# A change to a kernel

A Trainium2 kernel in raw Bass. Each change is traced through the code before it is run; then its result is given, and at the end why.

## The inputs

From the reference program:

~~~python
kernel_name = 'mk_decoder_preln_d1_seqx_r8_863f4c'
~~~

The reference program's inputs, by name, type and shape:

~~~text
x: float32 [64, 64, 128]
ctx_1024: float32 [64, 64, 128]
L0_attn_W_in: float32 [256, 128]
L0_attn_b_in: float32 [256]
L0_attn_W_s: float32 [128, 128]
L0_attn_b_s: float32 [128]
L0_attn_W_o: float32 [128, 128]
L0_attn_b_o: float32 [128]
L0_ffn_router_w: float32 [7, 128]
L0_ffn_routing_bias: float32 [7]
L0_ffn_sw1: float32 [352, 128]
L0_ffn_sw2: float32 [128, 352]
L0_ffn_sw3: float32 [352, 128]
L0_ffn_ew1: float32 [7, 352, 128]
L0_ffn_ew2: float32 [7, 128, 352]
L0_ffn_ew3: float32 [7, 352, 128]
~~~

## The kernel

This version passes the check below. Parts that the changes do not touch are left out, as marked.

~~~python
from contextlib import ExitStack
import numpy as np
import concourse.bass as bass
from concourse import mybir
F32 = mybir.dt.float32
F32R = mybir.dt.float32r
BF16 = mybir.dt.bfloat16
I32 = mybir.dt.int32
U32 = mybir.dt.uint32
ALU = mybir.AluOpType
ACT = mybir.ActivationFunctionType
AX_X = mybir.AxisListType.X
P = 128
NSEQ, T, D = 64, 64, 128
TOK = NSEQ * T
NT = TOK // P
CT = 4
NC = NT // CT
CW = CT * P
NE = 7
SH = NE
HID = 352
KC = 3
KW = [128, 128, HID - 256]
NS = (TOK - NE) // P + NE
NB4 = (NS + 2) // 4
ROW = D + 2
GT = 8
NG = NT // GT
CAP = TOK + P
TABLE = NE * CAP + (NS - NT) * P
EPS = 1e-5
BIG = 1e30
class Track:
    def __init__(self, sem):
        self.sem, self.n = sem, 0
    def __call__(self, ins, by=1):
        self.n += by
        ins.then_inc(self.sem, by)
        return (self.sem, self.n)
def after(eng, *marks):
    for m in marks:
        if m is not None:
            eng.wait_ge(m[0], m[1])
def program(nc, x, ctx, ctxT, w_gT, w_v, b_in, w_sT, b_s, w_oT, b_o, router, r_bias, w13, w2, out):
    pe, dve, act, pool, sp = nc.tensor, nc.vector, nc.scalar, nc.gpsimd, nc.sync
    stack = ExitStack()
    with stack:
        def sem(name):
            return stack.enter_context(nc.semaphore(name))
        def sb(name, shape, dt=F32, at=stack, side=None):
            return at.enter_context(nc.sbuf_tensor(name, shape, dt, side=side))
        pe_done, dve_done, act_done, pool_done = (Track(sem(n)) for n in ("pe_done", "dve_done", "act_done", "pool_done"))
        bank = [stack.enter_context(nc.psum_tensor(f"bank{i}", [P, 512], F32)) for i in range(8)]
        def load(eng, dst, src, name):
            s = sem(name)
            eng.dma_start(dst, src).then_inc(s, 16)
            return (s, 16)
        def rows(ap):
            return ap.rearrange("b t d -> (b t) d").rearrange("(n p) d -> p n d", p=P)
        dist = nc.dram_tensor("dist", [NSEQ, T, T], F32, kind="Internal").ap()
        routed = nc.dram_tensor("routed", [TABLE, ROW], F32, kind="Internal").ap()
# ... lines 63 to 69 left out
        ident = sb("ident", [P, P])
# ... lines 71 to 76 left out
        BNR = 4
# ... lines 78 to 84 left out
        def fetch_table(func):
            act_done(act.activation(scratch[:, :], ident[0:1, 0:1], func))
            after(act, (act_done.sem, act_done.n))
# ... lines 88 to 90 left out
        m_ident = pool_done(pool.affine_select(out=ident[:, :], in_=ident[:, :], compare_op=ALU.not_equal, fill=1.0,
                                               base=0, pattern=[[-1, P]], channel_multiplier=1))
# ... lines 93 to 116 left out
        fill = sb("fill", [P, ROW])
        Q = NSEQ
        HT2 = T // 2
        RR = 4
        near = sb("near", [P, HT2, T], at=early, side="right")
        dd = sb("dd", [P, HT2, T], at=early, side="right")
        R = sb("R", [P, RR, T + 1])
        even = sb("even", [P, T], BF16)
        odd = sb("odd", [P, T], BF16)
        W = sb("W", [P, HT2 + 1])
# ... lines 127 to 137 left out
        def moments(k, c, src_ready):
            g = len(bn_read) % BNR
            after(dve, src_ready, bn_read[-BNR] if len(bn_read) >= BNR else None)
            marks = [dve_done(dve.bn_stats(bn[:, g, t, :], xr[:, c * CT + t, :])) for t in range(CT)]
            for t in range(CT):
                after(dve, marks[t])
                m = dve_done(dve.bn_aggr(mvs[:, k, c * CT + t, :], bn[:, g, t, :]))
            bn_read.append(m)
            return m
        def rstd_of(k, c, m):
            s = slice(c * CT, (c + 1) * CT)
            after(dve, m)
            m = dve_done(dve.tensor_scalar(ve[:, k, s], mvs[:, k, s, 1], EPS, None, ALU.add))
            after(pool, m, m_half)
            return pool_done(pool.tensor_tensor(rstds[:, k, s], ve[:, k, s], half[:, s], ALU.pow))
        def ln_stats(k, c, src_ready):
            return rstd_of(k, c, moments(k, c, src_ready))
        def normalise(k, n, dst):
            return dve_done(dve.tensor_scalar(dst, xr[:, n, :], mvs[:, k, n, 0:1], rstds[:, k, n:n + 1], ALU.subtract, ALU.mult))
        with ExitStack() as st:
# ... lines 158 to 162 left out
            bias = sb("bias", [P, 6], at=st)
            bo = sb("bo", [P, D], at=st)
            bo_hi = sb("bo_hi", [P, D], F32R, at=st)
            bo_lo = sb("bo_lo", [P, D], at=st)
            bo_2 = sb("bo_2", [P, D], F32R, at=st)
            one = sb("one", [P, P], at=st)
            one_r = sb("one_r", [P, P], F32R, at=st)
            pick = sb("pick", [P, 2, CT, P], at=st)
            pick_r = sb("pick_r", [P, 2, CT, P], F32R, at=st)
            cT = sb("cT", [P, TOK], at=st)
            sq = sb("sq", [P, 2, CT, D], at=st)
            norms = sb("norms", [P, NC, 2, CT], at=st)
            shift1 = sb("shift1", [P, 2, CT], at=st)
            halves = sb("halves", [P, 2, P], F32R, at=st)
            normT = sb("normT", [P, 2, P], F32R, at=st)
            xn = sb("xn", [P, 2, CT, D], at=st)
            xnT = sb("xnT", [P, 2, CW], at=st)
            keep = sb("keep", [P, 2, CW], at=st)
# ... lines 181 to 183 left out
            sn = sb("sn", [P, 2, CT, D], at=st)
            sT = sb("sT", [P, 2, CW], at=st)
            d2 = sb("d2", [P, 2, CT, T], at=early, side="right")
# ... lines 187 to 199 left out
            m_rt = load(sp, rt[:, :], router, "rt_in")
            m_w13 = {e: load(sp, w13_sb[:, e, :] if e < NE else w13_sh[:, :], w13[:, e, :], f"w13_in{e}") for e in range(NE, -1, -1)}
            m_w2 = {e: load(sp, w2_sb[:, e, :, :], w2[:, e, :, :], f"w2_in{e}") for e in range(NE, -1, -1)}
            m = pool_done(pool.memset(one[:, :], 1.0))
            after(pool, m)
            m_one = pool_done(pool.affine_select(out=one[:, :], in_=one[:, :], compare_op=ALU.is_ge, fill=0.0,
                                                 base=1, pattern=[[0, P]], channel_multiplier=-1))
            m_sel = pool_done(pool.memset(pick[:, :, :, :], 0.0))
            X_T, Z, SV, OUT, S_T, NORM, AB = bank[0:7]
            after(act, m_ident)
            fetch_table(ACT.Sigmoid)
            def keep_warm(count):
                for _ in range(count):
                    pe_done(pe.matmul(bank[7][:, :], warm[:, 0:P], warm[:, :], start=True, stop=True))
            after(pe, m_warm)
            keep_warm(14)
# ... lines 216 to 222 left out
            def fold_biases():
                after(act, m_w[3], m_w[4])
                act_done(act.mul(bias[:, 3:4], bias[:, 0:1], -1.0))
                m_nb = act_done(act.mul(bias[:, 4:5], bias[:, 2:3], -1.0))
                after(act, m_bin, m_nb)
                return act_done(act.activation(bias[:, 5:6], NORM[:, 0:1], ACT.Identity, bias=bias[:, 4:5], scale=-1.0))
            hist = {}
            s_dist = [sem("dist_even"), sem("dist_odd")]
            s_near = sem("near_in")
            dist_rows = dist.rearrange("k i j -> (k i) j").rearrange("(n p) j -> p n j", p=P)
            SC = NSEQ // NC
            def fetch_distances(c):
                sp.wait_ge(s_dist[c % 2], (c // 2 + 1) * 16)
                for u in range(2):
                    sp.dma_start(near[u * Q + c * SC:u * Q + (c + 1) * SC, :, :],
                                 dist[c * SC:(c + 1) * SC, u * HT2:(u + 1) * HT2, :]).then_inc(s_near, 16)
            def old(name, c):
                return hist.get((name, c))
            def mark(name, c, m):
                hist[(name, c)] = m
                return m
            def need(name, c):
                assert c < 0 or (name, c) in hist, (name, c)
                return hist.get((name, c))
            def span(c):
                return slice(c * CT, (c + 1) * CT)
            def stats_in(c):
                mark("mom0", c, moments(0, c, x_in[c]))
            def variance_in(c):
                mark("rstd", c, rstd_of(0, c, need("mom0", c)))
            def normed_in(c, ahead=None):
                b, s = c % 2, span(c)
                after(dve, need("rstd", c), need("xnT", c - 2), need("xadd", c - 2))
                for t in range(CT):
                    m_xn = normalise(0, c * CT + t, xn[:, b, t, :])
                    if t == 0 and ahead is not None:
                        variance_in(ahead)
                after(pe, m_xn, m_ident, need("xnT", c - 1))
                for t in range(CT):
                    m_t = pe_done(pe.transpose(X_T[:, t * P:(t + 1) * P], xn[:, b, t, :], ident[:, :]))
                after(pool, m_xn)
                mark("xadd", c, pool_done(pool.tensor_tensor(xr[:, s, :], xr[:, s, :], xn[:, b, :, :], ALU.add)))
                after(act, m_t, need("SVp", c - 2))
                mark("xnT", c, act_done(act.copy(xnT[:, b, :], X_T[:, :])))
            def gates_of(c):
                b = c % 2
                after(pe, need("xnT", c), m_w[0], need("keep", c - 1))
                mark("Zp", c, pe_done(pe.matmul(Z[:, :], w_g[:, :], xnT[:, b, :], start=True, stop=True)))
                after(pe, m_fold, need("tanh", c - 1))
                mark("SVp", c, pe_done(pe.matmul(SV[:, :], w_sv[:, :], xnT[:, b, :], start=True, stop=True)))
            def squash(c):
                b = c % 2
                after(act, need("Zp", c), need("scan", c - 2), m_bias)
                mark("keep", c, act_done(act.activation(keep[:, b, :], Z[:, :], ACT.Sigmoid, bias=bias[:, 3:4], scale=-1.0)))
                after(act, need("SVp", c))
                mark("tanh", c, act_done(act.activation(sv[:, b, :], SV[:, :], ACT.Tanh, bias=bias[:, 5:6], scale=-1.0)))
            def squares(c):
                b = c % 2
                after(act, cn_in[c], need("sq", c - 2))
                for t in range(CT):
                    m = act_done(act.activation(sq[:, b, t, :], cn[:, c * CT + t, :], ACT.Square, accum_out=norms[:, c, 1, t:t + 1]))
                mark("sq", c, m)
            def values(c):
                b = c % 2
                after(dve, need("keep", c), need("tanh", c))
                mark("gv", c, dve_done(dve.scalar_tensor_tensor(gv[:, b, :], keep[:, b, :], 1.0, sv[:, b, :], ALU.subtract, ALU.mult)))
            def scan_states(c):
                b = c % 2
                after(dve, need("gv", c))
                m = dve_done(dve.memset(keep[:, b, 0:CW:T], 0.0))
                after(dve, m, need("OUTp", c - 2))
                mark("scan", c, dve_done(dve.tensor_tensor_scan(h[:, b, :], keep[:, b, :], gv[:, b, :], 0.0, ALU.mult, ALU.add)))
            def project(c):
                b = c % 2
                o = OUT if c < NC - 1 else SV
                after(pe, m_bo2, need("x1", c - 1) if c < NC - 1 else need("tanh", c))
                pe_done(pe.matmul(o[:, :], one_r[:, :], bo_2[:, None, :].to_broadcast([P, CT, D]), start=True, stop=False, skip_group_check=True))
                after(pe, need("scan", c), m_w[5])
                for t in range(CT):
                    m = pe_done(pe.matmul(o[:, t * D:(t + 1) * D], h[:, b, t * P:(t + 1) * P], w_o[:, :], start=False, stop=True, skip_group_check=True))
                mark("OUTp", c, m)
            def joined(c):
                s = span(c)
                o = OUT if c < NC - 1 else SV
                after(dve, need("OUTp", c), need("xadd", c))
                mark("x1", c, dve_done(dve.tensor_tensor(xr[:, s, :], o[:, :].rearrange("p (t d) -> p t d", d=D), xr[:, s, :], ALU.add)))
            def state_stats(c):
                mark("mom1", c, moments(1, c, need("x1", c)))
            def state_rows(c):
                b, s = c % 2, span(c)
                m_r2 = mark("rstd1", c, rstd_of(1, c, need("mom1", c)))
                after(pool, m_r2, need("sn", c - 2))
                if c < NC - 2:
                    m = pool_done(pool.tensor_tensor(shift1[:, b, :], mvs[:, 1, s, 0], rstds[:, 1, s], ALU.mult))
                    after(pool, m)
                    mark("shift1", c, pool_done(pool.tensor_scalar(shift1[:, b, :], shift1[:, b, :], -1.0, None, ALU.mult)))
                m = pool_done(pool.tensor_tensor(norms[:, c, 0, :], rstds[:, 1, s], rstds[:, 1, s], ALU.mult))
                after(pool, m)
                m = pool_done(pool.tensor_scalar(norms[:, c, 0, :], norms[:, c, 0, :], -D * EPS, float(D), ALU.mult, ALU.add))
                parts = halves[:, b, 0:64].rearrange("p (a k) -> p a k", a=2)
                after(pool, m, need("sq", c), m_halves, need("normt", c - 2))
                m = pool_done(pool.tensor_copy(parts[:, :, 0:CT], norms[:, c, :, :]))
                after(pool, m)
                mark("halves", c, pool_done(pool.tensor_tensor(parts[:, :, CT:2 * CT], norms[:, c, :, :], parts[:, :, 0:CT].bitcast(F32), ALU.subtract)))
            def state_normed(c):
                b = c % 2
                own = 1 if c < NC - 2 else CT
                after(dve, need("rstd1", c), need("sTt", c - 2))
                for t in range(own):
                    mark("sn_dve", c, normalise(1, c * CT + t, sn[:, b, t, :]))
                if own < CT:
                    after(act, need("shift1", c), need("sTt", c - 2))
                    for t in range(own, CT):
                        n = c * CT + t
                        mark("sn", c, act_done(act.activation(sn[:, b, t, :], xr[:, n, :], ACT.Identity, bias=shift1[:, b, t:t + 1], scale=rstds[:, 1, n:n + 1])))
            def state_turned(c):
                b = c % 2
                after(pe, need("sn_dve", c), need("sn", c) if c < NC - 2 else None, need("sT", c - 1))
                for t in range(CT):
                    m = pe_done(pe.transpose(S_T[:, t * P:(t + 1) * P], sn[:, b, t, :], ident[:, :]))
                m_t = mark("sTt", c, m)
                after(pe, need("halves", c), need("normT", c - 1), m_bias)
                m_nt = mark("normt", c, pe_done(pe.transpose(NORM[:, 0:P], halves[:, b, :].bitcast(F32), ident[:, :])))
                after(act, m_t, need("ABp", c - 2))
                mark("sT", c, act_done(act.mul(sT[:, b, :], S_T[:, :], -2.0)))
                after(act, m_nt)
                mark("normT", c, act_done(act.copy(normT[:, b, :], NORM[:, 0:P])))
            def product(c):
                b = c % 2
                after(pe, need("sT", c), need("normT", c), m_pick, cT_in[c])
                after(pe, *((need("d2", c - 1),) if c < NC - 1 else (need("xnT", c), need("keep", c))))
                for t in range(CT):
                    a = slice(t * P, (t + 1) * P)
                    o = AB if c < NC - 1 else (X_T, Z)[t // 2]
                    pe_done(pe.matmul(o[:, a], cT[:, c * CW + t * P:c * CW + (t + 1) * P], sT[:, b, a], start=True, stop=False, skip_group_check=True))
                    pe_done(pe.matmul(o[:, a], pick_r[:, 0, t, :], normT[:, b, :], start=False, stop=False, skip_group_check=True))
                    mark(("ABt", t), c, pe_done(pe.matmul(o[:, a], normT[:, b, :], pick_r[:, 1, t, :], start=False, stop=True, skip_group_check=True)))
                mark("ABp", c, need(("ABt", CT - 1), c))
            def evict(c):
                b = c % 2
                after(act, need("ABp", c))
                if c >= 2:
                    act.wait_ge(s_dist[b], c // 2 * 16)
                for q in range(2):
                    r = slice(q * T, (q + 1) * T)
                    m = mark("d2", c, act_done(act.activation(d2[r, b, :, :], AB[r, :].rearrange("p (t j) -> p t j", t=CT)[:, :, r], ACT.Relu)))
                if c:
                    fetch_distances(c - 1)
                after(sp, m)
                sp.dma_start(dist_rows[:, c * CT:(c + 1) * CT, :], d2[:, b, :, :]).then_inc(s_dist[b], 16)
            def evict_last():
                c, b = NC - 1, (NC - 1) % 2
                for eng in (act, dve):
                    eng.wait_ge(s_dist[b], c // 2 * 16)
                for part in range(2):
                    eng, o = (act, dve)[part], (X_T, Z)[part]
                    two = slice(2 * part, 2 * part + 2)
                    after(eng, need(("ABt", 2 * part + 1), c))
                    done = []
                    for q in range(2):
                        r = slice(q * T, (q + 1) * T)
                        left = o[r, :].rearrange("p (t j) -> p t j", t=CT)[:, two, r]
                        if part:
                            done.append(dve_done(dve.tensor_scalar(d2[r, b, two, :], left, 0.0, None, ALU.max)))
                        else:
                            done.append(act_done(act.activation(d2[r, b, two, :], left, ACT.Relu)))
                    for q in range(2):
                        r = slice(q * T, (q + 1) * T)
                        queue = act if q else sp
                        after(queue, done[q])
                        for t in range(2 * part, 2 * part + 2):
                            k = 2 * (c * CT + t) + q
                            queue.dma_start(near[k:P:Q, :, :], d2[r, b, t, :]).then_inc(s_near, 16)
                fetch_distances(c - 1)
            stats_in(0)
            variance_in(0)
            stats_in(1)
            normed_in(0, 1)
            keep_warm(2)
            m_bias = fold_biases()
            after(act, m_one, m_bo)
            act_done(act.copy(one_r[:, :], one[:, :]))
            m_bohi = act_done(act.copy(bo_hi[:, :], bo[:, :]))
            gates_of(0)
            squash(0)
            stats_in(2)
            normed_in(1, 2)
            squares(0)
            gates_of(1)
            squash(1)
            after(dve, m_bohi, m_ident)
            m = dve_done(dve.tensor_tensor(bo_lo[:, :], bo[:, :], bo_hi[:, :].bitcast(F32), ALU.subtract))
            after(dve, m)
            m = dve_done(dve.tensor_scalar(bo_lo[:, :], bo_lo[:, :], ident[:, 1:2], None, ALU.mult))
            after(dve, m)
            m_bo2 = dve_done(dve.scalar_tensor_tensor(bo_2[:, :], bo_hi[:, :].bitcast(F32), ident[:, 0:1], bo_lo[:, :], ALU.mult, ALU.add))
            stats_in(3)
            normed_in(2, 3)
            for base in (0, 4, 32, 36):
                side = pick[:, base // 32, :, :]
                after(pool, m_sel)
                m_sel = pool_done(pool.affine_select(out=side, in_=side, compare_op=ALU.not_equal, fill=1.0,
                                                 base=-base, pattern=[[-1, CT], [0, P]], channel_multiplier=1))
            m_pick = m_sel
            m_halves = pool_done(pool.memset(halves[:, :, :].bitcast(F32), 0.0))
            squares(1)
            for c in range(NC - 2):
                values(c)
                if c:
                    state_rows(c - 1)
                scan_states(c)
                project(c)
                gates_of(c + 2)
                squares(c + 2)
                if c >= 2:
                    evict(c - 2)
                if c + 4 < NC:
                    stats_in(c + 4)
                if c:
                    state_normed(c - 1)
                squash(c + 2)
                if c == 0:
                    after(act, m_pick)
                    m_pick = act_done(act.copy(pick_r[:, :, :, :], pick[:, :, :, :]))
                else:
                    state_turned(c - 1)
                if c + 3 < NC:
                    normed_in(c + 3, c + 4 if c + 4 < NC else None)
                if c:
                    product(c - 1)
                joined(c)
                state_stats(c)
            c = NC - 2
            values(c)
# ... lines 457 to 464 left out
            scan_states(c + 1)
            project(c + 1)
            product(c - 1)
            keep_warm(5)
            state_stats(c)
            state_rows(c)
            joined(c + 1)
            evict(c - 1)
            state_stats(c + 1)
            state_rows(c + 1)
            state_normed(c)
            state_turned(c)
            state_normed(c + 1)
            state_turned(c + 1)
            product(c)
            evict(c)
            product(c + 1)
            evict_last()
            m_dist = [(s_near, ((NC - 1) * 2 + SC) * 16)]
            stage1_end = [(t.sem, t.n) for t in (pe_done, dve_done, act_done, pool_done)]
        m1 = pool_done(pool.iota(prio_i[:, :], [[-1, NE]], base=NE, channel_multiplier=0))
        m2 = pool_done(pool.iota(i128_i[:, :], [[P, NT]], base=0, channel_multiplier=0))
        after(pool, m1)
        pool_done(pool.tensor_copy(prio[:, :], prio_i[:, :]))
# ... lines 489 to 501 left out
        pool_done(pool.affine_select(out=tri[:, :], in_=tri[:, :], compare_op=ALU.is_gt, fill=0.0,
                                     base=0, pattern=[[1, P]], channel_multiplier=-1))
# ... lines 504 to 537 left out
        with ExitStack() as st:
            ROWS = [slice(0, 16), slice(16, 28), slice(28, 32)]
# ... lines 540 to 544 left out
            F = sb("F", [P, HT2, T + 1], BF16, at=st)
# ... lines 546 to 552 left out
            Wd = sb("Wd", [P, 2, 2, T], BF16, at=st)
            act_done(act.mul(minus_r[:, :], ident[:, :], -1.0))
            fetch_table(ACT.Sqrt)
            blocks = [slice(0, 2), slice(2, 6), slice(6, 14), slice(14, 32)]
            for e in (pe, dve, act, pool):
                after(e, *stage1_end)
            pool_done(pool.memset(gate2[:, :, 0:1], 2.0 * T))
            m_pads = pool_done(pool.memset(stop[:, :, 0:1], 0.0))
            m_wd = pool_done(pool.memset(Wd[:, :, :, :], 0.0))
            after(act, *m_dist)
            m_dd = []
            ahead = [a[0:Q, :, :].rearrange("q i j -> q (i j)") for a in (dd, near)]
            back = [a[Q:P, :, :].rearrange("q i j -> q (i j)") for a in (dd, near)]
            for r in blocks:
                a = slice(r.start * T, r.stop * T)
                act_done(act.activation(ahead[0][:, a], ahead[1][:, a], ACT.Sqrt))
                m_dd.append(act_done(act.activation(back[0][:, a], back[1][:, ::-1][:, a], ACT.Sqrt)))
            after(sp, m_tri, m_dd[-1])
            m_rb = load(sp, rb[:, :], r_bias.rearrange("(a e) -> a e", a=1).broadcast_to([P, NE]), "l_rb")
            spare = routed[NE * CAP:, :].rearrange("(k p) r -> p k r", p=P)
            m_spare = load(sp, spare, fill[:, None, :].to_broadcast([P, NS - NT, ROW]), "spare_out")
            row_dd = [next((m_dd[k] for k, r in enumerate(blocks) if r.start == i), None) for i in range(HT2)]
            def keep_busy(count):
                for _ in range(count):
                    pe_done(pe.matmul(bank[5][:, :], warm[:, 0:P], warm[:, :], start=True, stop=True))
# ... lines 578 to 580 left out
            LOW = bank[2:5] + bank[6:8]
            splits = -(-NE * 2 * HID // CW)
            weights = {}
            def block(k):
                return slice(k * CW, min((k + 1) * CW, NE * 2 * HID))
            def high_part(k):
                a = block(k)
                after(act, m_w13[a.start // (2 * HID)], m_w13[(a.stop - 1) // (2 * HID)])
                weights["hi", k] = act_done(act.copy(hi_flat[:, a], raw_flat[:, a]))
                o = LOW[k % len(LOW)][:, 0:a.stop - a.start]
                after(pe, m_w13[a.start // (2 * HID)], m_w13[(a.stop - 1) // (2 * HID)], weights.get(("lo", k - len(LOW))))
                pe_done(pe.matmul(o, ident[:, :], raw_flat[:, a], start=True, stop=False))
                pe.wait_ge(*weights["hi", k])
                weights["rest", k] = pe_done(pe.matmul(o, minus_r[:, :], hi_flat[:, a], start=False, stop=True))
            def low_part(k):
                a = block(k)
                act.wait_ge(*weights["rest", k])
                weights["lo", k] = act_done(act.copy(lo_flat[:, a], LOW[k % len(LOW)][:, 0:a.stop - a.start]))
            def gates(k):
                r = ROWS[k]
                after(act, m_nl[r.stop - 1], m_pads)
                m_gate[k] = act_done(act.mul(gate2[:, r, 1:], nl[:, r, :], 2.0 * T))
            def stops(k):
                r = ROWS[k]
                n = r.stop - r.start
                after(dve, m_up[r.stop - 1])
                m_stop[k] = dve_done(dve.tensor_tensor(stop[:, r, 1:], yu[:, r, :], even[:, None, :].to_broadcast([P, n, T]), ALU.add))
            def spread(k):
                r = ROWS[k]
                after(dve, m_stop[k], m_gate[k])
                flat = [a[:, r, :].rearrange("q i j -> q (i j)") for a in (F, gate2, stop)]
                m = dve_done(dve.tensor_tensor_scan(*flat, 0.0, ALU.max, ALU.min))
                after(dve, m)
                m_dF[k] = dve_done(dve.tensor_tensor(dF[:, r, :], F[:, r, 1:], F[:, r, 0:T], ALU.subtract))
# ... lines 615 to 619 left out
            SW, WT = bank[1], bank[0]
# ... lines 621 to 694 left out
            def __init__(self, a):
                self.flat, self.at = a[:, :, :].rearrange("p n d -> p (n d)"), 0
            def take(self, *shape, parts=P):
                n = int(np.prod(shape))
                a = self.flat[0:parts, self.at:self.at + n]
                self.at += n
                assert self.at <= NT * D
                names = " ".join("abc"[:len(shape)])
                return a.rearrange(f"p ({names}) -> p {names}", **dict(zip(names.split(), shape))) if len(shape) > 1 else a
# ... lines 704 to 719 left out
        XB = 12
# ... lines 721 to 729 left out
        ALIGN, X_T, RING, Y, ROUTE = bank[0], bank[2], (bank[3], bank[4], bank[5], bank[1]), bank[6], bank[7]
        NR = len(RING)
        RANK = ROUTE[:, 256:256 + NE * GT].rearrange("p (e n) -> p e n", n=GT)
        TOTAL = ROUTE[:, 384:384 + NE]
# ... lines 734 to 739 left out
        OWN = 2
        def distance_to_middle(c):
            after(act, m_mid, m_iota, old("al", c - 2))
            for t in range(CT):
                mark(("abs", t), c, act_done(act.activation(mk[:, c % 2, t, :], iota_f[:, :], ACT.Abs,
                                                            bias=middle[:, c * CT + t:c * CT + t + 1])))
        def mask(c):
            dve.wait_ge(*m_reach)
            for t in range(CT):
                n = c * CT + t
                dve.wait_ge(*old(("abs", t), c))
                mark(("mask", t), c, dve_done(dve.tensor_scalar(mk[:, c % 2, t, :], mk[:, c % 2, t, :], reach[:, n:n + 1], None, ALU.is_le)))
        def align(c):
            after(pe, old("x2", c - 1))
            for t in range(CT):
                pe.wait_ge(*old(("mask", t), c))
                m = pe_done(pe.matmul(ALIGN[:, t * D:(t + 1) * D], mk[:, c % 2, t, :], cn[:, c * CT + t, :], start=True, stop=True))
            mark("al", c, m)
        def add_aligned(c):
            s = slice(c * CT, (c + 1) * CT)
            dve.wait_ge(*old("al", c))
            m = mark("x2", c, dve_done(dve.tensor_tensor(xr[:, s, :], ALIGN[:, :].rearrange("p (t d) -> p t d", d=D), xr[:, s, :], ALU.add)))
            m = mark("rstd", c, ln_stats(2, c, m))
            if c < OWN:
                return
            after(pool, m)
            m = pool_done(pool.tensor_tensor(shift[:, s], mvs[:, 2, s, 0], rstds[:, 2, s], ALU.mult))
            after(pool, m, m_minus)
            mark("shift", c, pool_done(pool.tensor_tensor(shift[:, s], shift[:, s], minus[:, s], ALU.mult)))
        def normed(c):
            if c < OWN:
                dve.wait_ge(*old("rstd", c))
                for t in range(CT):
                    m = normalise(2, c * CT + t, pay[:, c * CT + t, 0:D])
                mark("norm", c, m)
                return
            act.wait_ge(*old("shift", c))
            for t in range(CT):
                n = c * CT + t
                m = act_done(act.activation(pay[:, n, 0:D], xr[:, n, :], ACT.Identity, bias=shift[:, n:n + 1], scale=rstds[:, 2, n:n + 1]))
            mark("norm", c, m)
        def turned(c):
            after(pe, old("norm", c), old("xT", c - 1))
            for t in range(CT):
                m = pe_done(pe.transpose(X_T[:, t * P:(t + 1) * P], pay[:, c * CT + t, 0:D], ident[:, :]))
            mark("turned", c, m)
        def keep_turned(c):
            act.wait_ge(*old("turned", c))
            mark("xT", c, act_done(act.copy(xT[:, c * CW:(c + 1) * CW], X_T[:, :])))
        def three(o, left, right):
            (a_hi, a_lo), (b_hi, b_lo) = left, right
            pe.matmul(o, a_hi, b_hi, start=True, stop=False, skip_group_check=True)
            pe.matmul(o, a_hi, b_lo, start=False, stop=False, skip_group_check=True)
            return pe.matmul(o, a_lo, b_hi, start=False, stop=True, skip_group_check=True)
        def logits(c):
            after(pe, old("xT", c), m_rt, old("clip", c // 2 - 1) if c % 2 == 0 else old("pos", c // 2 - 1))
            for t in range(CT):
                k = (c % 2) * CT + t
                n = c * CT + t
                m = pe_done(pe.matmul(ROUTE[:, k * (NE + 1):(k + 1) * (NE + 1)], xT[:, n * P:(n + 1) * P], rt[:, :], start=True, stop=True))
            mark("logit", c, m)
        def chain(ins):
            m = dve_done(ins)
            after(dve, m)
            return m
        def over_e(a):
            return a[:, :, None].to_broadcast([P, GT, NE])
# ... lines 807 to 856 left out
        putting = {"next": 0}
        def put_rows(count):
            for n in range(putting["next"], min(putting["next"] + count, NT)):
                if not old("pos", n // GT):
                    break
                after(pool, old("pos", n // GT), old("w", n // GT), old("norm", n // CT), m_id if n == 0 else None)
                pool.indirect_dma_start(routed, bass.IndirectOffsetOnAxis(ap=pos_i[:, n:n + 1], axis=0), pay[:, n, :], None,
                                        bounds_check=TABLE - 1).then_inc(s_put, 16)
                putting["next"] = n + 1
        free = {}
        def down(o, pieces):
            for k, (hk, w) in enumerate(pieces):
                ins = pe.matmul(o, hk, w, start=(k == 0), stop=(k == KC - 1), skip_group_check=True)
            return ins
# ... lines 871 to 884 left out
        def multiply(c, k, m_u, m_g):
            j, kw = c * KC + k, KW[k]
            u = (2 * j + 1) % NR
            after(dve, m_g, m_u, free.get(("h", c % 2)) if k == 0 else None)
            m = dve_done(dve.tensor_tensor(h[0:kw, c % 2, k, :], RING[u][0:kw, :], g[0:kw, j % 2, :], ALU.mult))
            free[("ring", u)] = free[("g", j % 2)] = m
            return m
        def down_all(c, m_h):
            after(pe, m_h, m_w2[SH], old("x3", c - 1))
            for t in range(CT):
                r = slice(t * P, (t + 1) * P)
                m = pe_done(down(Y[:, t * D:(t + 1) * D], [(h[0:KW[k], c % 2, k, r], w2_sb[0:KW[k], SH, k, :]) for k in range(KC)]))
            free[("h", c % 2)] = m
            return m
        def finish_x3(c, m_y):
            assert old("w_sh", c // 2)
            after(dve, m_y, old("w_sh", c // 2))
            for t in range(CT):
                n = c * CT + t
                m = dve_done(dve.scalar_tensor_tensor(xr[:, n, :], Y[:, t * D:(t + 1) * D], w_sh[:, n:n + 1], xr[:, n, :], ALU.mult, ALU.add))
            mark("x3", c, m)
        def store_x3(c):
            after(sp, old("x3", c))
            sp.dma_start(rows(out)[:, c * CT:(c + 1) * CT, :], xr[:, c * CT:(c + 1) * CT, :]).then_inc(s_x3, 16)
# ... lines 909 to 933 left out
        X = [bank[7][:, CW - P:], bank[1][:, CW - P:]]
        def turn_x(s):
            pe.wait_ge(s_xi[s % XB], (s // XB + 1) * 16)
            pe.transpose(X[s % 2], xs[:, s % XB, 0:D], ident[:, :]).then_inc(s_x, 1)
        def high_x(s):
            act.wait_ge(s_x, s + 1)
            act.copy(xs_hi[:, s % 2, :], X[s % 2]).then_inc(s_xh, 1)
        def low_x(s):
            dve.wait_ge(s_xh, s + 1)
            dve.tensor_tensor(xs_lo[:, s % 2, :], X[s % 2], xs_hi[:, s % 2, :].bitcast(F32), ALU.subtract).then_inc(s_xT, 1)
# ... lines 944 to 993 left out
        def advance(gens):
            return [gen for gen in gens if next(gen, "end") != "end"]
        expert, routing = shared(), {}
        def step(r):
            if 0 <= r < NG:
                next(routing[r], None)
# ... lines 1000 to 1070 left out
        A, U, Y, HT = (bank[3], bank[0]), (bank[4], bank[5]), (bank[7], bank[1]), (bank[6], bank[2])
# ... lines 1072 to 1074 left out
        def sp_tiles():
# ... lines 1076 to 1081 left out
            for e in range(NE):
                base = sp.snap(fill_reg[e], min_val=e * CAP, max_val=e * CAP + TOK)
                sp.dma_start(routed[bass.ds(base, P), :], fill[:, :]).then_inc(s_end[e], 16)
            for c in range(4, NC - 2):
                store_x3(c)
            sp.wait_ge(s_put, NT * 16)
            after(sp, m_rows, m_spare, *((s_end[e], 16) for e in range(NE)))
            for s in range(NS):
# ... lines 1090 to 1095 left out
                base = sp.snap(row_reg[s % 4], min_val=0, max_val=TABLE - P)
                sp.dma_start(xs[:, s % XB, :], routed[bass.ds(base, P), :]).then_inc(s_xi[s % XB], 16)
        def pe_tiles():
            up_reg = [pe.alloc_register(f"up_expert{k}") for k in range(4)]
            down_reg = [pe.alloc_register(f"down_expert{k}") for k in range(4)]
            pe.load(up_reg, up_at[0:1, 0:4])
            for s in range(NS + 2):
                i, j, k = s % 2, (s + 1) % 2, s % 4
                if s < NS:
# ... lines 1105 to 1109 left out
                    if s == 1:
                        pe.wait_ge(*old("x3", NC - 1))
                    three(A[i][:, 0:HID], left, (hi_flat[:, bass.ds(base, HID)], lo_flat[:, bass.ds(base, HID)])).then_inc(s_a, 1)
                    if s == 0:
                        pe.wait_ge(*old(("x3", 3), NC - 1))
                    three(U[i][:, 0:HID], left, (hi_flat[:, bass.ds(base + HID, HID)], lo_flat[:, bass.ds(base + HID, HID)])).then_inc(s_u, 1)
                if k == 0:
                    pe.load(down_reg, down_at[0:1, s:s + 4])
# ... lines 1118 to 1139 left out
        def act_tiles():
            for s in range(NS + 1):
# ... lines 1142 to 1152 left out
                if s >= 1:
# ... lines 1154 to 1156 left out
                    act.copy(h[:, j, 0:2, 0:P], HT[j][:, 0:2 * P].rearrange("p (k t) -> p k t", k=2))
                    act.copy(h[0:KW[2], j, 2, 0:P], HT[j][0:KW[2], 2 * P:3 * P]).then_inc(s_hT, 1)
        def dve_tiles():
            for s in range(NS + 2):
# ... lines 1161 to 1174 left out
        def pool_tiles():
            pool.wait_ge(s_x3, NC * 16)
            for s in range(NS):
                pool.wait_ge(s_ys, s + 1)
                pool.indirect_dma_start(out_rows, bass.IndirectOffsetOnAxis(ap=xs[:, s % XB, ROW - 1:ROW].bitcast(U32), axis=0),
                                        y[:, s % 4, :], None, bounds_check=TOK - 1, oob_is_err=False,
                                          compute_op=ALU.add).then_inc(s_o[s % 4], 16)
# ... lines 1182 to 1189 left out
_OUTS = [((64, 64, 128), "float32")]
def kernel(**inputs):
# ... lines 1192 to 1213 left out
    for name, a in args_np.items():
        a = _np.ascontiguousarray(a)
        arrays[f"in_{name}"] = a
        args.append(nc.dram_tensor(f"in_{name}", a.shape, _mybir.dt.from_np(a.dtype), kind="ExternalInput").ap())
    args.append(nc.dram_tensor("out_0", (64, 64, 128), _mybir.dt.float32, kind="ExternalOutput").ap())
# ... lines 1219 to 1222 left out
~~~

## The check

Each version is built for the chip and then run in the instruction-level simulator with its race detector on. The run must end, and the outputs must be finite and agree with the reference within bounds. A version can fail by a data race, a semaphore race, a deadlock, NaN or inf, wrong values, a read of memory that it has not written, or a refusal by the build. The simulator fills memory that was never written with NaN and refuses most reads of bytes that still belong to an earlier tile.

## Change 1, to the kernel above

~~~diff
--- before.py
+++ after.py
@@ -167,7 +167,7 @@
             bo_2 = sb("bo_2", [P, D], F32R, at=st)
             one = sb("one", [P, P], at=st)
             one_r = sb("one_r", [P, P], F32R, at=st)
-            pick = sb("pick", [P, 2, CT, P], at=st)
+            pick = sb("pick", [P, 2, CT], at=st)
             pick_r = sb("pick_r", [P, 2, CT, P], F32R, at=st)
             cT = sb("cT", [P, TOK], at=st)
             sq = sb("sq", [P, 2, CT, D], at=st)
@@ -204,7 +204,12 @@
             after(pool, m)
             m_one = pool_done(pool.affine_select(out=one[:, :], in_=one[:, :], compare_op=ALU.is_ge, fill=0.0,
                                                  base=1, pattern=[[0, P]], channel_multiplier=-1))
-            m_sel = pool_done(pool.memset(pick[:, :, :, :], 0.0))
+            after(pool, m_ident)
+            for side in range(2):
+                a = slice(32 * side, 32 * side + CT)
+                b = slice(32 * side + CT, 32 * side + 2 * CT)
+                m_pick = pool_done(pool.tensor_tensor(pick[:, side, :], ident[:, a], ident[:, b], ALU.add))
+            m_halves = pool_done(pool.memset(halves[:, :, :].bitcast(F32), 0.0))
             X_T, Z, SV, OUT, S_T, NORM, AB = bank[0:7]
             after(act, m_ident)
             fetch_table(ACT.Sigmoid)
@@ -228,7 +233,8 @@
                 return act_done(act.activation(bias[:, 5:6], NORM[:, 0:1], ACT.Identity, bias=bias[:, 4:5], scale=-1.0))
             hist = {}
             s_dist = [sem("dist_even"), sem("dist_odd")]
-            s_near = sem("near_in")
+            s_near, s_late = sem("near_in"), sem("late_in")
+            SOON = 8
             dist_rows = dist.rearrange("k i j -> (k i) j").rearrange("(n p) j -> p n j", p=P)
             SC = NSEQ // NC
             def fetch_distances(c):
@@ -265,15 +271,25 @@
                 after(act, m_t, need("SVp", c - 2))
                 mark("xnT", c, act_done(act.copy(xnT[:, b, :], X_T[:, :])))
             def gates_of(c):
+                gate_of(c)
+                value_of(c)
+            def gate_of(c):
                 b = c % 2
                 after(pe, need("xnT", c), m_w[0], need("keep", c - 1))
                 mark("Zp", c, pe_done(pe.matmul(Z[:, :], w_g[:, :], xnT[:, b, :], start=True, stop=True)))
-                after(pe, m_fold, need("tanh", c - 1))
+            def value_of(c):
+                b = c % 2
+                after(pe, need("xnT", c), m_fold, need("tanh", c - 1))
                 mark("SVp", c, pe_done(pe.matmul(SV[:, :], w_sv[:, :], xnT[:, b, :], start=True, stop=True)))
             def squash(c):
+                squash_gate(c)
+                squash_value(c)
+            def squash_gate(c):
                 b = c % 2
                 after(act, need("Zp", c), need("scan", c - 2), m_bias)
                 mark("keep", c, act_done(act.activation(keep[:, b, :], Z[:, :], ACT.Sigmoid, bias=bias[:, 3:4], scale=-1.0)))
+            def squash_value(c):
+                b = c % 2
                 after(act, need("SVp", c))
                 mark("tanh", c, act_done(act.activation(sv[:, b, :], SV[:, :], ACT.Tanh, bias=bias[:, 5:6], scale=-1.0)))
             def squares(c):
@@ -329,7 +345,7 @@
                 own = 1 if c < NC - 2 else CT
                 after(dve, need("rstd1", c), need("sTt", c - 2))
                 for t in range(own):
-                    mark("sn_dve", c, normalise(1, c * CT + t, sn[:, b, t, :]))
+                    mark("sn_dve", c, mark(("sn", t), c, normalise(1, c * CT + t, sn[:, b, t, :])))
                 if own < CT:
                     after(act, need("shift1", c), need("sTt", c - 2))
                     for t in range(own, CT):
@@ -347,17 +363,42 @@
                 mark("sT", c, act_done(act.mul(sT[:, b, :], S_T[:, :], -2.0)))
                 after(act, m_nt)
                 mark("normT", c, act_done(act.copy(normT[:, b, :], NORM[:, 0:P])))
+            def last_turned():
+                c, b = NC - 1, (NC - 1) % 2
+                after(pe, need("sT", c - 1), need("x1", c - 1))
+                for part in range(2):
+                    o = (S_T, OUT)[part]
+                    for t in range(2 * part, 2 * part + 2):
+                        pe.wait_ge(*need(("sn", t), c))
+                        m = pe_done(pe.transpose(o[:, t % 2 * P:(t % 2 + 1) * P], sn[:, b, t, :], ident[:, :]))
+                    if part == 0:
+                        after(pe, need("halves", c), need("normT", c - 1))
+                        m_nt = mark("normt", c, pe_done(pe.transpose(NORM[:, 0:P], halves[:, b, :].bitcast(F32), ident[:, :])))
+                    after(act, m, need("ABp", c - 2))
+                    mark("sT", c, mark(("sT", part), c, act_done(act.mul(sT[:, b, 2 * part * P:2 * (part + 1) * P], o[:, 0:2 * P], -2.0))))
+                    if part == 0:
+                        after(act, m_nt)
+                        mark("normT", c, act_done(act.copy(normT[:, b, :], NORM[:, 0:P])))
+            def last_product():
+                c, b = NC - 1, (NC - 1) % 2
+                after(pe, m_pick, cT_in[c], need("xnT", c), need("keep", c))
+                for part in range(2):
+                    o = (X_T, Z)[part]
+                    pe.wait_ge(*need(("sT", part), c))
+                    for t in range(2 * part, 2 * part + 2):
+                        a = slice(t * P, (t + 1) * P)
+                        pe_done(pe.matmul(o[:, a], cT[:, c * CW + t * P:c * CW + (t + 1) * P], sT[:, b, a], start=True, stop=False, skip_group_check=True))
+                        pe.wait_ge(*need("normT", c))
+                        pe_done(pe.matmul(o[:, a], pick_r[:, 0, t, :], normT[:, b, :], start=False, stop=False, skip_group_check=True))
+                        mark(("ABt", t), c, pe_done(pe.matmul(o[:, a], normT[:, b, :], pick_r[:, 1, t, :], start=False, stop=True, skip_group_check=True)))
             def product(c):
                 b = c % 2
-                after(pe, need("sT", c), need("normT", c), m_pick, cT_in[c])
-                after(pe, *((need("d2", c - 1),) if c < NC - 1 else (need("xnT", c), need("keep", c))))
+                after(pe, need("sT", c), need("normT", c), m_pick, cT_in[c], need("d2", c - 1))
                 for t in range(CT):
                     a = slice(t * P, (t + 1) * P)
-                    o = AB if c < NC - 1 else (X_T, Z)[t // 2]
-                    pe_done(pe.matmul(o[:, a], cT[:, c * CW + t * P:c * CW + (t + 1) * P], sT[:, b, a], start=True, stop=False, skip_group_check=True))
-                    pe_done(pe.matmul(o[:, a], pick_r[:, 0, t, :], normT[:, b, :], start=False, stop=False, skip_group_check=True))
-                    mark(("ABt", t), c, pe_done(pe.matmul(o[:, a], normT[:, b, :], pick_r[:, 1, t, :], start=False, stop=True, skip_group_check=True)))
-                mark("ABp", c, need(("ABt", CT - 1), c))
+                    pe_done(pe.matmul(AB[:, a], cT[:, c * CW + t * P:c * CW + (t + 1) * P], sT[:, b, a], start=True, stop=False, skip_group_check=True))
+                    pe_done(pe.matmul(AB[:, a], pick_r[:, 0, t, :], normT[:, b, :], start=False, stop=False, skip_group_check=True))
+                    mark("ABp", c, pe_done(pe.matmul(AB[:, a], normT[:, b, :], pick_r[:, 1, t, :], start=False, stop=True, skip_group_check=True)))
             def evict(c):
                 b = c % 2
                 after(act, need("ABp", c))
@@ -370,61 +411,64 @@
                     fetch_distances(c - 1)
                 after(sp, m)
                 sp.dma_start(dist_rows[:, c * CT:(c + 1) * CT, :], d2[:, b, :, :]).then_inc(s_dist[b], 16)
-            def evict_last():
+            def evict_last_two():
+                c, b = NC - 2, (NC - 2) % 2
+                after(dve, need("ABp", c))
+                dve.wait_ge(s_dist[b], c // 2 * 16)
+                for q in range(2):
+                    r = slice(q * T, (q + 1) * T)
+                    m = mark("d2", c, dve_done(dve.tensor_scalar(d2[r, b, :, :], AB[r, :].rearrange("p (t j) -> p t j", t=CT)[:, :, r], 0.0, None, ALU.max)))
+                fetch_distances(c - 1)
+                after(sp, m)
+                sp.dma_start(dist_rows[:, c * CT:(c + 1) * CT, :], d2[:, b, :, :]).then_inc(s_dist[b], 16)
                 c, b = NC - 1, (NC - 1) % 2
-                for eng in (act, dve):
-                    eng.wait_ge(s_dist[b], c // 2 * 16)
+                dve.wait_ge(s_dist[b], c // 2 * 16)
                 for part in range(2):
-                    eng, o = (act, dve)[part], (X_T, Z)[part]
-                    two = slice(2 * part, 2 * part + 2)
-                    after(eng, need(("ABt", 2 * part + 1), c))
-                    done = []
+                    o, two = (X_T, Z)[part], slice(2 * part, 2 * part + 2)
+                    after(dve, need(("ABt", 2 * part + 1), c))
                     for q in range(2):
                         r = slice(q * T, (q + 1) * T)
                         left = o[r, :].rearrange("p (t j) -> p t j", t=CT)[:, two, r]
-                        if part:
-                            done.append(dve_done(dve.tensor_scalar(d2[r, b, two, :], left, 0.0, None, ALU.max)))
-                        else:
-                            done.append(act_done(act.activation(d2[r, b, two, :], left, ACT.Relu)))
-                    for q in range(2):
-                        r = slice(q * T, (q + 1) * T)
+                        m = dve_done(dve.tensor_scalar(d2[r, b, two, :], left, 0.0, None, ALU.max))
                         queue = act if q else sp
-                        after(queue, done[q])
+                        after(queue, m)
                         for t in range(2 * part, 2 * part + 2):
                             k = 2 * (c * CT + t) + q
-                            queue.dma_start(near[k:P:Q, :, :], d2[r, b, t, :]).then_inc(s_near, 16)
-                fetch_distances(c - 1)
+                            for u in range(2):
+                                a = q * T + u * HT2
+                                queue.dma_start(near[u * Q + k:u * Q + k + 1, 0:SOON, :], d2[a:a + SOON, b, t, :]).then_inc(s_near, 16)
+                fetch_distances(NC - 2)
+                after(sp, m)
+                sp.dma_start(dist_rows[:, c * CT:(c + 1) * CT, :], d2[:, b, :, :]).then_inc(s_dist[b], 16)
+                sp.wait_ge(s_dist[b], (c // 2 + 1) * 16)
+                for u in range(2):
+                    sp.dma_start(near[u * Q + c * SC:u * Q + (c + 1) * SC, SOON:, :],
+                                 dist[c * SC:(c + 1) * SC, u * HT2 + SOON:(u + 1) * HT2, :]).then_inc(s_late, 16)
             stats_in(0)
             variance_in(0)
             stats_in(1)
             normed_in(0, 1)
             keep_warm(2)
             m_bias = fold_biases()
-            after(act, m_one, m_bo)
-            act_done(act.copy(one_r[:, :], one[:, :]))
-            m_bohi = act_done(act.copy(bo_hi[:, :], bo[:, :]))
             gates_of(0)
             squash(0)
             stats_in(2)
             normed_in(1, 2)
+            after(act, m_one, m_bo)
+            act_done(act.copy(one_r[:, :], one[:, :]))
+            m_bohi = act_done(act.copy(bo_hi[:, :], bo[:, :]))
             squares(0)
             gates_of(1)
             squash(1)
+            stats_in(3)
+            normed_in(2, 3)
+            keep_warm(6)
             after(dve, m_bohi, m_ident)
             m = dve_done(dve.tensor_tensor(bo_lo[:, :], bo[:, :], bo_hi[:, :].bitcast(F32), ALU.subtract))
             after(dve, m)
             m = dve_done(dve.tensor_scalar(bo_lo[:, :], bo_lo[:, :], ident[:, 1:2], None, ALU.mult))
             after(dve, m)
             m_bo2 = dve_done(dve.scalar_tensor_tensor(bo_2[:, :], bo_hi[:, :].bitcast(F32), ident[:, 0:1], bo_lo[:, :], ALU.mult, ALU.add))
-            stats_in(3)
-            normed_in(2, 3)
-            for base in (0, 4, 32, 36):
-                side = pick[:, base // 32, :, :]
-                after(pool, m_sel)
-                m_sel = pool_done(pool.affine_select(out=side, in_=side, compare_op=ALU.not_equal, fill=1.0,
-                                                 base=-base, pattern=[[-1, CT], [0, P]], channel_multiplier=1))
-            m_pick = m_sel
-            m_halves = pool_done(pool.memset(halves[:, :, :].bitcast(F32), 0.0))
             squares(1)
             for c in range(NC - 2):
                 values(c)
@@ -432,7 +476,7 @@
                     state_rows(c - 1)
                 scan_states(c)
                 project(c)
-                gates_of(c + 2)
+                gate_of(c + 2)
                 squares(c + 2)
                 if c >= 2:
                     evict(c - 2)
@@ -440,16 +484,20 @@
                     stats_in(c + 4)
                 if c:
                     state_normed(c - 1)
-                squash(c + 2)
+                squash_gate(c + 2)
                 if c == 0:
                     after(act, m_pick)
-                    m_pick = act_done(act.copy(pick_r[:, :, :, :], pick[:, :, :, :]))
+                    m_pick = act_done(act.copy(pick_r[:, :, :, :], pick[:, :, :, None].to_broadcast([P, 2, CT, P])))
                 else:
                     state_turned(c - 1)
+                value_of(c + 2)
+                squash_value(c + 2)
                 if c + 3 < NC:
                     normed_in(c + 3, c + 4 if c + 4 < NC else None)
                 if c:
                     product(c - 1)
+                else:
+                    keep_warm(8)
                 joined(c)
                 state_stats(c)
             c = NC - 2
@@ -465,22 +513,21 @@
             scan_states(c + 1)
             project(c + 1)
             product(c - 1)
-            keep_warm(5)
+            keep_warm(3)
             state_stats(c)
             state_rows(c)
             joined(c + 1)
             evict(c - 1)
+            state_normed(c)
+            state_turned(c)
             state_stats(c + 1)
             state_rows(c + 1)
-            state_normed(c)
-            state_turned(c)
             state_normed(c + 1)
-            state_turned(c + 1)
             product(c)
-            evict(c)
-            product(c + 1)
-            evict_last()
-            m_dist = [(s_near, ((NC - 1) * 2 + SC) * 16)]
+            last_turned()
+            last_product()
+            evict_last_two()
+            m_soon, m_late = (s_near, ((NC - 1) * 2 + 2 * SC) * 16), (s_late, 2 * 16)
             stage1_end = [(t.sem, t.n) for t in (pe_done, dve_done, act_done, pool_done)]
         m1 = pool_done(pool.iota(prio_i[:, :], [[-1, NE]], base=NE, channel_multiplier=0))
         m2 = pool_done(pool.iota(i128_i[:, :], [[P, NT]], base=0, channel_multiplier=0))
@@ -553,18 +600,19 @@
             Wd = sb("Wd", [P, 2, 2, T], BF16, at=st)
             act_done(act.mul(minus_r[:, :], ident[:, :], -1.0))
             fetch_table(ACT.Sqrt)
-            blocks = [slice(0, 2), slice(2, 6), slice(6, 14), slice(14, 32)]
+            blocks = [slice(0, 2), slice(2, SOON), slice(SOON, 16), slice(16, 32)]
             for e in (pe, dve, act, pool):
                 after(e, *stage1_end)
             pool_done(pool.memset(gate2[:, :, 0:1], 2.0 * T))
             m_pads = pool_done(pool.memset(stop[:, :, 0:1], 0.0))
             m_wd = pool_done(pool.memset(Wd[:, :, :, :], 0.0))
-            after(act, *m_dist)
+            after(act, m_soon)
             m_dd = []
             ahead = [a[0:Q, :, :].rearrange("q i j -> q (i j)") for a in (dd, near)]
             back = [a[Q:P, :, :].rearrange("q i j -> q (i j)") for a in (dd, near)]
             for r in blocks:
                 a = slice(r.start * T, r.stop * T)
+                after(act, m_late if r.start == SOON else None)
                 act_done(act.activation(ahead[0][:, a], ahead[1][:, a], ACT.Sqrt))
                 m_dd.append(act_done(act.activation(back[0][:, a], back[1][:, ::-1][:, a], ACT.Sqrt)))
             after(sp, m_tri, m_dd[-1])
~~~

### Trace

1. Hunks in order.
 - `pick` shrinks to [P,2,CT]. It is built on Pool from `ident`, and `m_halves` moves up.
 - `s_late` and `SOON = 8` are added.
 - `gates_of` and `squash` are split into gate and value parts (banks Z, SV).
 - `state_normed` adds marks `("sn", t)`.
 - `last_turned` (S_T, OUT, NORM) and `last_product` (X_T, Z) are new, and `product` writes AB only.
 - `evict_last_two` runs on DVE. It sends part of chunk 7 straight to `near` and the rest through `dist`.
 - The prologue, loop and tail calls are reordered, and `keep_warm` counts change.
 - `m_soon` and `m_late` replace `m_dist`. The Sqrt blocks become 0:2, 2:8, 8:16, 16:32.

2. `pick`. The old selects put 1.0 at p = base+t for bases 0, 4 (side 0) and 32, 36 (side 1). The new sum for side 0 is `ident[:, 0:4]` + `ident[:, 4:8]`, which is 1 at p = t and p = t+4. Side 1 uses columns 32:36 and 36:40. The values are the same. `after(pool, m_ident)` precedes the reads, both operands are in SBUF, and the ACT copy waits on the second add's mark. The broadcast source has one partition dim and three free dims, matching `pick_r`. Closed.

3. `m_halves`. The memset comes before any `state_rows`, which waits on `m_halves` before writing `parts`. Closed.

4. Split gates. Can `xnT[:, b, :]` be overwritten before `value_of` reads it? `normed_in(c+3)` makes ACT wait on `need("SVp", c+1)`, marked one trip earlier. At c=0 that is SVp(1), from the prologue. At c=4 `normed_in(7)` waits on SVp(5), marked at c=3.
 PE order in a trip is project, gate_of(c+2), transposes of c-1, value_of(c+2). ACT order is squash_gate, sT and normT copies, squash_value. Each wait points at something issued earlier, so there is no cycle. `value_of` waits on tanh(c+1), which frees SV. Closed.

5. Tail with NC=8. `state_turned(6)` waits sT(5), ABp(4) and halves(6).
 `last_turned` reuses S_T after sT(6) and OUT after x1(6). `project(7)` uses SV, so OUT has no other user. Part 0 fills S_T columns 0:256 and part 1 fills OUT 0:256. ACT copies them to `sT` columns 0:256 and 256:512 of b=1. ABp(5), the last reader of that half of `sT` and `normT`, is waited on.
 `("sn", t)` exists for all four t, because `own = CT` at c=7. NORM waits normT(6). Lines 457 to 464, which would hold joined(6), are left out; the `need` asserts would catch a missing mark.

6. `last_product`. X_T is free after xnT(7) and Z after keep(7), and both are waited on. t=0,1 use X_T columns 0:256 and t=2,3 use Z columns 256:512. Each slice finishes its three matmuls before the next `start=True`, so the bank-wide clearing of bits that the Trainium skill's page "PSUM — Partial Sum Buffer" describes does no harm. DVE reads X_T after ABt(1) while PE writes Z, a different bank. Closed.

7. `evict_last_two`, chunk 6. b=0, so DVE waits `s_dist[0]` ≥ 48, reached by chunks 0, 2 and 4. It reads AB after ABp(6). `fetch_distances(5)` waits `s_dist[1]` ≥ 48, from chunks 1, 3 and 5. The chunk 6 store raises `s_dist[0]` to 64.
 Chunk 7: b=1, the wait is 48, and `d2[:, 1]` is free. Closed.

8. Counts. `s_near` receives two DMAs for each fetch 0..6, which makes 14. The direct ones are 2 parts × 2 q × 2 t × 2 u = 16. The total is 30 × 16 = 480, and `m_soon` is (14+16)×16 = 480. `s_late` receives 32 and is waited at 32. `fetch_distances(6)` waits `s_dist[0]` ≥ 64, and the late part waits `s_dist[1]` ≥ 64. A direct DMA moves 8×64 = 512 elements into [1,8,64], so sizes agree. The counts close.

9. Which rows of `near` does each semaphore cover? For k = 56..63 and u in 0, 1, the direct DMA writes `near[u * Q + k:u * Q + k + 1, 0:SOON, :]`. On partitions 56..63 and on partitions 120..127 this is local rows 0..7. The late DMA writes `near[u * Q + c * SC:..., SOON:, :]`, rows 8..31 of the same partitions, signalled only by `s_late`.

10. Which rows do the first blocks read? `ahead` takes `near[0:Q]` forward. Block 0:2 reads rows 0,1 and block 2:8 reads rows 2..7, all covered by `m_soon` for u=0. Closed for that half.

11. `back` reads `back[1][:, ::-1][:, a]`. The flat row has 32×64 = 2048 elements. Block 0 has a = 0:128, and after reversal it touches elements 2047 down to 1920, local rows 31 and 30. Block 1 has a = 128:512, elements 1919 down to 1536, rows 29 down to 24. These reads span partitions 64..127, so they include `near[120:128, 24:32, :]`, which only the late DMA writes.

12. Does anything order those reads after the late DMA? `after(act, m_late if r.start == SOON else None)` waits only before block 8:16. The earlier waits are `m_soon`, on `s_near` alone, and `stage1_end`, which holds only compute marks. SP issues the late DMA after `fetch_distances(6)`, but even a landed fetch says nothing about it; the Trainium skill's page "DMA: Bandwidth & Descriptors" gives the completion semaphore as the ordering a DMA's reader has. No path covers it: the read and the write are unordered on every schedule. The old code waited for all of `near` in `m_dist` before block 0, so the reversed read was safe there.

13. Remaining blocks. Blocks 8:16 and 16:32 follow `m_late`, and they need u=1 rows 23 down to 0, all landed. The 2:8 boundary matches `SOON`. `row_dd` is built from `blocks` by its starts, so it follows the new list. The late read of `d2` comes from a buffer held in `early`, not in `st`. These close.

14. Weighing. The one fault is the reversed half: ACT's Sqrt on `near[64:128]` for rows 31..24 runs without the wait on `s_late`, while SP's DMA into partitions 120..127 is still pending or in flight. Depending on timing, the read could also pick up unwritten NaN bytes, but the missing order is certain on any schedule and the race detector is on. The forecast is a data race on `near`, with a read of unwritten memory or NaN as the nearest alternative.

Verdict before the run: it fails with a data race (chance of passing: 4 in 100).

### Result

The version read memory that it had not written, or went out of bounds.

~~~text
RuntimeError: Attempt to read data for sbuf tensor near (id: 45) accessed memory that's partially uninitialized
~~~

## Trying a fix

Steps 11 and 12 found it: the message's `near` (id: 45) is the source of the reversed Sqrt, whose partially uninitialized bytes fit partitions 120..127, rows 24..31. The direct DMAs must send those rows for `u` = 1; waiting for `m_late` earlier would defeat the split.

~~~diff
--- before.py
+++ after.py
@@ -436,6 +436,7 @@
                             k = 2 * (c * CT + t) + q
                             for u in range(2):
-                                a = q * T + u * HT2
-                                queue.dma_start(near[u * Q + k:u * Q + k + 1, 0:SOON, :], d2[a:a + SOON, b, t, :]).then_inc(s_near, 16)
+                                i = u * (HT2 - SOON)
+                                a = q * T + u * HT2 + i
+                                queue.dma_start(near[u * Q + k:u * Q + k + 1, i:i + SOON, :], d2[a:a + SOON, b, t, :]).then_inc(s_near, 16)
                 fetch_distances(NC - 2)
                 after(sp, m)
@@ -443,6 +444,8 @@
                 sp.wait_ge(s_dist[b], (c // 2 + 1) * 16)
                 for u in range(2):
-                    sp.dma_start(near[u * Q + c * SC:u * Q + (c + 1) * SC, SOON:, :],
-                                 dist[c * SC:(c + 1) * SC, u * HT2 + SOON:(u + 1) * HT2, :]).then_inc(s_late, 16)
+                    i = (1 - u) * SOON
+                    j = i + HT2 - SOON
+                    sp.dma_start(near[u * Q + c * SC:u * Q + (c + 1) * SC, i:j, :],
+                                 dist[c * SC:(c + 1) * SC, u * HT2 + i:u * HT2 + j, :]).then_inc(s_late, 16)
             stats_in(0)
             variance_in(0)
~~~

For `u` = 1 the direct DMAs now fill rows 24..31 and the late one rows 0..23; `u` = 0 keeps its rows. Blocks 0:2 and 2:8 then read only what `m_soon` covers in both halves. DMA counts stay 30 on `s_near` and 2 on `s_late`, and shapes still agree. The remaining risk is a second fault in the reordered tail or in left-out lines that the early stop hid. Chance of passing: 87 in 100.

The patched version passed the check.

The check found no read of unwritten bytes, race or wrong value in the patched version; it was not run on a chip. The patch cures the fault by changing which rows each DMA carries, and adds no wait. It gives up nothing: `m_soon`, `m_late`, the blocks and the DMA counts stay. The other hunks passed together with it, so none is proven alone. The left-out lines of the tail, and any other reader of `near` in left-out lines, are covered by the run alone.

## Why change 1 failed

Data is readable once the semaphore of the DMA that writes it has reached its full count. The Trainium skill's page "DMA: Bandwidth & Descriptors" states this for completion semaphores. Before the change, `after(act, *m_dist)` counted every write of `near` ahead of the first block, so the order in which `back` walked the rows did not matter.

A chip could be harmed too, since nothing there orders the read after the DMA either: ACT could take stale bytes as distances (not run).

The trace in hindsight. Steps 9 to 12 reached the cause, and the patched version bears them out. Step 14 went wrong in ranking: it put the race first because "the missing order is certain on any schedule", and made the unwritten read only the nearest alternative.

Step 12 followed the order of events on SP only in part: it left out the chunk 7 store and the wait for it. SP issues `fetch_distances(NC - 2)`, then the chunk 7 store, then `sp.wait_ge(s_dist[b], (c // 2 + 1) * 16)`, and only then the late DMA. `m_soon` needs the fetch and the direct DMAs. The late DMA cannot even be issued before a further store has landed, and then needs its own completion. ACT can therefore well arrive first, at bytes that no earlier line shown writes, and the message shows that it did. That pointed to a read of unwritten memory as the first thing reported.

Step 13 is loosely worded. "The late read of `d2`" holds for the direct DMAs and the chunk 7 store, which read `d2`. The DMA counted on `s_late` reads `dist`.

To carry over. When one wait on a filled buffer is split by row range, map every reader's indices, reversed views included, to the semaphore that covers them. If a read is uncovered, follow the issuing queue to see whether the write can have been issued by then: in the simulator, a first fill that has not been issued can show up as a read of unwritten memory, as it did here.
